# A change to a kernel

A Trainium2 kernel in raw Bass. Each change is traced through the code before it is run; then its result is given, and at the end why.

## The inputs

The reference program's inputs, by name, type and shape:

~~~text
x: float32 [8, 256, 1024]
ctx_4096: float32 [8, 256, 1024]
pos_BxS2: int32 [8, 256]
mask_BxSxS2_ik0: int32 [8, 256, 256]
L0_xattn_Wq: float32 [1024, 4096]
L0_xattn_Wk: float32 [1024, 1024]
L0_xattn_Wv: float32 [1024, 1024]
L0_xattn_Wo: float32 [4096, 1024]
L0_ffn_qweight: int32 [128, 1024]
L0_ffn_qzeros: int32 [8, 128]
L0_ffn_scales: float32 [8, 1024]
L0_ffn_bias: float32 [1024]
~~~

## The kernel

This version passes the check below. Parts that the changes do not touch are left out, as marked.

~~~python
from contextlib import ExitStack
import numpy as np
import concourse.bass as bass
from concourse import mybir
ALU = mybir.AluOpType
ACT = mybir.ActivationFunctionType
F32 = mybir.dt.float32
F32R = mybir.dt.float32r
I32 = mybir.dt.int32
U8 = mybir.dt.uint8
AX = mybir.AxisListType
P = 128
E = 1024
KT = E // P
B, S = 8, 256
H, KVH, D = 32, 8, 128
HD2 = D // 2
HALVES = 2
HB = B // HALVES
HT = HB * S
TT = HT // P
CT = 512
NW = 512
PAIRS = H // 2
# ... lines 25 to 35 left out
M1, M7, M4, M5, M3, M2, M6 = range(7)
# ... lines 37 to 40 left out
D_M1, D_M2, D_M6, D_M7, D_M4, D_M5, D_M3 = range(7)
D_RIGHT = (4, 5, 1, 2, 3, 0, 6)
KS = KT // 2
# ... lines 44 to 52 left out
def build(nc, x, ctx_t, x_tiles, x_pieces, pos, mask, wq, wk, wv, wo, qweight, qzeros, scales, bias, table, ident, out):
# ... lines 54 to 56 left out
    with ExitStack() as stack:
        def sem(name):
            return stack.enter_context(nc.semaphore(name))
        def dram(name, shape):
            return nc.dram_tensor(name, shape, F32, kind="Internal").ap()
        def sb(name, shape, dt):
            return stack.enter_context(nc.sbuf_tensor(name, shape, dt))
        identity = sb("identity", [P, P], F32)
        xring = [sb(f"xring{i}", [P, E], F32) for i in range(2)]
        wraw = [sb(f"wraw{i}", [P, E], F32) for i in range(2)]
# ... lines 67 to 70 left out
        ln_tmp = sb("ln_tmp", [P, 4, 2 * TT], F32)
# ... lines 72 to 75 left out
        ps = stack.enter_context(nc.psum_tensor("ps", [P, 8, NW], F32))
        with ExitStack() as early:
            def sb_ab(name, shape, dt):
                return early.enter_context(nc.sbuf_tensor(name, shape, dt))
# ... lines 80 to 92 left out
        with ExitStack() as late:
            def sb_c(name, shape, dt):
                return late.enter_context(nc.sbuf_tensor(name, shape, dt))
            a_parts = sb_c("a_parts", [P, 2, 2, E], F32R)
            b_parts = sb_c("b_parts", [P, 2, 2, NW], F32R)
            left_c = sb_c("left_c", [P, KS, E], F32)
            rows = sb_c("rows", [P, 16, E], F32)
            turned = sb_c("turned", [P, 8 * E], F32)
            left_b = sb_c("left_b", [P, KS, E], F32)
            left_m = sb_c("left_m", [P, 2, E], F32)
            bias_rows = sb_c("bias_rows", [P, E], F32)
            spare = sb_c("spare", [P, 8, NW], F32)
            xn = sb_c("xn", [P, 4, E], F32)
# ... lines 106 to 136 left out
        rope_half = [rope_tmp, s_buf[:, 0:2 * NW].rearrange("p (a n) -> p a n", a=2)]
# ... lines 138 to 142 left out
        w_raw = [b[:, :].rearrange("p (k d) -> p k d", k=KT) for b in wraw]
        mask_i = o_buf[:, :, :, :, :].bitcast(I32).rearrange("p a b c k -> p a b c k")
        packed, scale_rows = turned[:, 0:E].bitcast(I32), turned[:, E:2 * E]
        zeros_f = turned[:, 2 * E:3 * E].bitcast(I32)
        w_pair = turned[:, 3 * E:5 * E].rearrange("p (h c) -> p h c", h=2)
        w_sums = turned[:, 5 * E:7 * E].rearrange("p (o c) -> p o c", o=4)
# ... lines 149 to 155 stand in the diff
        x_in = [sem(f"x_in{i}") for i in range(4)]
        raw_in = [sem(f"raw_in{i}") for i in range(2)]
        table_in, rope_in = sem("table_in"), [sem(f"rope_in{c}") for c in range(2)]
# ... lines 159 to 189 left out
        left_hi, left_lo = sem("left_hi"), sem("left_lo")
        right_sum, right_hi, right_lo = sem("right_sum"), sem("right_hi"), sem("right_lo")
        step_done, m_done, m_out = sem("step_done"), sem("m_done"), sem("m_out")
        m_spared, m_added = sem("m_spared"), sem("m_added")
        side_in, main_in = [sem(f"side_in{k}") for k in range(KS)], [sem(f"main_in{k}") for k in range(KS)]
        w_made, w_summed, w_stored = sem("w_made"), sem("w_summed"), sem("w_stored")
        y_act, y_turned = sem("y_act"), sem("y_turned")
# ... lines 197 to 203 stand in the diff
        held = sem("held")
        first_in = [sem(f"first_in{i}") for i in range(2)]
        pool_first = sem("pool_first")
        KH = KT // 2
        block = stack.enter_context(nc.Block())
        def products(eng, dst, left, right, ks, first, last):
            for k in ks:
                lh, ll = left(k)
                rh, rl = right(k)
                eng.matmul(dst, lh, rh, start=(k == first), stop=False)
                eng.matmul(dst, lh, rl, start=False, stop=False)
                mm = eng.matmul(dst, ll, rh, start=False, stop=(k == last))
            return mm
        def hold(eng):
            eng.sem_inc(held, 1)
# ... lines 219 to 224 left out
        def row_tile(r):
            tset, half, bb, qt = r // 8, r // 4 % 2, r // 2 % 2, r % 2
# ... lines 227 to 229 left out
        EVEN, ODD = 0, 8
        M_TO = {M1: ((ODD, 1, ALU.add),),
# ... lines 232 to 236 left out
                M6: ((ODD, 1, ALU.add),)}
# ... lines 238 to 245 left out
        STEPS = 7 * PAIRS
        DENSE_AT = (25, 27, 35, 37, 43, 45, 54, 56)
        SUMS_AT = (28, 38, 46, 57)
# ... lines 249 to 257 stand in the diff
            n = (s - STEPS) // KS + 1
# ... lines 259 to 271 stand in the diff
        def turned_block(tset, kt):
            return y_dram[tset, 4 * kt:4 * kt + 4].rearrange("q i a n -> (q i) (a n)")
        @block.sync
        def _(sp):
# ... lines 276 to 287 left out
            def load_head(i, src):
                if i >= 2:
                    sp.wait_ge(w_lo, i - 1)
                sp.dma_start(w_raw[i % 2], src).then_inc(raw_in[i % 2], 16)
            def load_rows(t):
                if t >= 2:
                    sp.wait_ge(ln_chain, 2 * t - 2)
                sp.dma_start(xring[t % 2][:, :], x_rows[t]).then_inc(x_in[t % 2], 16)
# ... lines 296 to 428 left out
            def attention(G, half, first=False, last=False, switch=False):
                g, nh = (0, 1) if switch else (G - half * 8 + 1, half)
                for u8 in range(UPG):
# ... lines 432 to 441 left out
                    if 0 <= j < 2 and not last:
                        src = wq[(2 * (p + 2) + j) % H] if switch else wq[G * 4 + (2 * par + 4 + j - 32 * half)]
# ... lines 444 to 489 left out
            def load_right(s):
# ... lines 491 to 506 left out
                elif m == M5:
                    sp.dma_start(raw[:, 0:NW], wo[p, 1, :, NW:E]).then_inc(right_in[s % 2], 16)
                else:
                    sp.dma_start(raw[:, 0:NW], wo[p, 0, :, 0:NW]).then_inc(right_in[s % 2], 16)
# ... lines 511 to 517 left out
            for s in range(4, STEPS):
# ... lines 519 to 525 left out
                if s < 20:
                    r = (s - 4 + 8) % 16
                    sp.dma_start(rows[:, r, :], x_rows[row_tile(r)]).then_inc(rows_in[r // 8], 16)
# ... lines 529 to 540 left out
                if s - 5 in SUMS_AT:
# ... lines 542 to 544 left out
                    sp.dma_start(w_dram[k, :, 4, :], w_pair[:, 0, 0:NW]).then_inc(w_stored, 16)
                    sp.dma_start(w_dram[k, :, 5:7, :], w_pair[:, 1, :].rearrange("p (o c) -> p o c", o=2)
                                 ).then_inc(w_stored, 16)
                if 93 <= s < 101:
                    sp.wait_ge(y_turned, 8)
                    j, a0 = (s - 93) // 2, (s - 93) % 2 * 2
                    for a in (a0, a0 + 1):
                        store_turned(sp, 0, 2 * j, 2 * j + 2, a, turned_stored[j])
                if s in (97, 99, 101, 103):
# ... lines 554 to 615 stand in the diff
            pe.wait_ge(pool_first, 1)
            for i in range(10):
                pe.matmul(ps[:, BK_T, 0:P], rope_tmp[:, 0, 0:P], rope_tmp[:, 0, 0:P], start=True, stop=True)
            def kv_bank(k):
# ... lines 620 to 624 left out
                return ps[:, BK_KV[k % 4], :]
# ... lines 626 to 638 left out
            def key_unit(k, head):
# ... lines 640 to 642 left out
                products(pe, kv_bank(k), lambda i: [wq_t[:, head % 2, i, l, :] for l in range(2)],
                         lambda i: [act_v[:, l, i, c * CT:(c + 1) * CT] for l in range(2)],
                         range(KT), 0, KT - 1).then_inc(kv_done, 1)
# ... lines 646 to 760 left out
            for m, (j, c) in enumerate(TILES):
# ... lines 762 to 770 left out
                products(pe, ps[:, BK_Q + m % 2, :], lambda k: [wq_t[:, j, k, l, :] for l in range(2)],
                         lambda k: [act_v[:, l, k, c * CT:(c + 1) * CT] for l in range(2)],
                         range(KT), 0, KT - 1).then_inc(q_done, 1)
# ... lines 774 to 780 left out
            def block_step(m, p, s, slot):
                pe.wait_ge(left_lo, s + 1)
                pe.wait_ge(right_lo, s + 1)
# ... lines 784 to 786 left out
                for i in range(8):
                    if begins:
                        if m > 0:
                            pe.wait_ge(m_out, 8 * (m - 1) + i + 1)
# ... lines 791 to 796 left out
                    lh, ll = [a_parts[:, slot, l, i * P:(i + 1) * P] for l in range(2)]
                    rh, rl = [b_parts[:, slot, l, :] for l in range(2)]
                    dst = ps[:, i, :]
                    pe.matmul(dst, lh, rh, start=(begins and not onto), stop=False, skip_group_check=True)
                    pe.matmul(dst, lh, rl, start=False, stop=False, skip_group_check=True)
                    mm = pe.matmul(dst, ll, rh, start=False, stop=ends, skip_group_check=True)
                    if i == 7:
                        mm.then_inc(step_done, 1)
                    elif ends:
                        mm.then_inc(m_done, 1)
            for m in range(7):
                block_step(m, 0, m * PAIRS, 0)
                with pe.Fori(0, 7) as h:
                    block_step(m, None, h * 2 + (m * PAIRS + 1), 1)
# ... lines 811 to 835 stand in the diff
            for s in range(STEPS, END):
                dense_step(s)
        @block.scalar
        def _(act):
            def ring_hi(item):
                act.wait_ge(c_in[item % 2], (item // 2 + 1) * 16)
                if C_WV1 <= item < C_H1 or item >= C_WV0:
                    a = item - (C_WV1 if item < C_H1 else C_WV0)
                    act.wait_ge(kv_done, V_H0_N0 + TT if item < C_H1 else V_H1_N1 + TT)
                    act.activation(wv_parts[:, 2 * a:2 * a + 2, 0, :], cring_wv[item % 2], ACT.Copy).then_inc(c_hi, 1)
# ... lines 846 to 849 left out
                act.activation(act_v[:, 0, :, t * P:(t + 1) * P], cring[item % 2], ACT.Copy).then_inc(c_hi, 1)
            def head_hi(i, count, freed=None):
# ... lines 852 to 854 left out
                act.activation(wq_t[:, i % 2, :, 0, :], w_raw[i % 2], ACT.Copy).then_inc(w_hi, 1)
            def value_hi(k):
# ... lines 857 to 859 left out
                act.activation(kv_out[k % 4][:, 0, :], ps[:, BK_KV[k % 4], :], ACT.Copy).then_inc(kv_hi, 1)
            def store_unit(k):
                act.wait_ge(kv_lo, k + 1)
                src = kv_out[k % 4].bitcast(F32)
                if is_value(k):
                    t = k % TT
                    n = 1 if V_H0_N1 <= k < K_H1 else 0
                    b, kt = (HB if k >= V_H1_N1 else 0) + t // 2, t % 2
                    dst = v_dram[b, :, kt, :, n * NW:(n + 1) * NW]
                else:
                    half, u = (0, k - K_H0) if k < V_H0_N1 else (1, k - K_H1)
                    dst = k_dram[u // 2, half * 2 + u % 2]
                act.dma_start(dst, src).then_inc(kv_stored[k % 4], 16)
            def key_hi(k, count):
                act.wait_ge(k_sum, count)
                act.wait_ge(kv_stored[k % 4], stores_before(k))
                act.activation(kv_out[k % 4][:, 0, :], rope_half[k % 2][:, 0, :], ACT.Copy, scale=SCALE).then_inc(kv_hi, 1)
# ... lines 877 to 954 left out
            def exponents(G, u8):
                par = u8 % 2
                for j in range(2):
                    act.wait_ge(max_done, G * 16 + (2 * u8 + j + 1))
                    for qt in range(2):
                        e = act.activation(probs[:, par, j, qt, :], score_v[:, par, j, qt * S:(qt + 1) * S], ACT.Exp,
                                           bias=neg_max[:, par, j, qt:qt + 1], scale=-1.0,
# ... lines 962 to 1050 left out
            def product_copied(m, n):
# ... lines 1052 to 1057 left out
                for i in range(8):
                    if i < 7:
                        act.wait_ge(m_done, 7 * m + i + 1)
                    else:
                        act.wait_ge(step_done, (m + 1) * PAIRS)
                    act.activation(spare[:, i, :], ps[:, i, :], ACT.Copy).then_inc(m_spared, 1)
            def root(value, first, n):
# ... lines 1065 to 1072 stand in the diff
                if s % PAIRS == 0:
                    two, n = spared(s // PAIRS - 1)
                    if two:
                        product_copied(s // PAIRS - 1, n)
                if s == 88:
                    root(2, 0, 8)
                if s in EVEN_AT:
                    for r in range(8):
                        if EVEN_AT[r] == s:
                            if r >= 4:
# ... lines 1083 to 1128 stand in the diff
            def ring_lo(item):
                dve.wait_ge(c_hi, item + 2)
                if C_WV1 <= item < C_H1 or item >= C_WV0:
                    a = item - (C_WV1 if item < C_H1 else C_WV0)
                    dst, hi, src = (wv_parts[:, 2 * a:2 * a + 2, 1, :], wv_parts[:, 2 * a:2 * a + 2, 0, :],
                                    cring_wv[item % 2])
                else:
                    t = item % TT if item < TT else item - C_H1
                    dst, hi, src = (act_v[:, 1, :, t * P:(t + 1) * P], act_v[:, 0, :, t * P:(t + 1) * P],
                                    cring[item % 2])
                dve.tensor_tensor(dst, src, hi.bitcast(F32), ALU.subtract).then_inc(c_lo, 1)
            def head_lo(i):
                dve.wait_ge(w_hi, i + 1)
                dve.tensor_tensor(wq_t[:, i % 2, :, 1, :], w_raw[i % 2], wq_t[:, i % 2, :, 0, :].bitcast(F32),
                                  ALU.subtract).then_inc(w_lo, 1)
            def value_lo(k):
                dve.wait_ge(kv_hi, k + 1)
                dve.tensor_tensor(kv_out[k % 4][:, 1, :], ps[:, BK_KV[k % 4], :], kv_out[k % 4][:, 0, :].bitcast(F32),
                                  ALU.subtract).then_inc(kv_lo, 1)
# ... lines 1148 to 1163 left out
            def key_lo(k):
                dve.wait_ge(kv_hi, k + 1)
                dve.scalar_tensor_tensor(kv_out[k % 4][:, 1, :], rope_half[k % 2][:, 0, :], SCALE,
                                         kv_out[k % 4][:, 0, :].bitcast(F32), ALU.mult, ALU.subtract).then_inc(kv_lo, 1)
# ... lines 1168 to 1172 left out
            def inverse_std(which, first, n):
                tiles = slice(first, first + n)
                dve.wait_ge(ln_chain, chain[0])
                for t in range(first, first + n):
                    dve.bn_aggr(mean_var[:, t, :], stats[:, t, :, :]).then_inc(ln_chain, 1)
                chain[0] += n
                dve.wait_ge(ln_chain, chain[0])
                dve.tensor_scalar(ln_tmp[:, 0, tiles], mean_var[:, tiles, 1], EPS, None, ALU.add).then_inc(ln_var, 1)
                dve.wait_ge(ln_root, which + 1)
                y, w, v = ln_tmp[:, 2, tiles], ln_tmp[:, 3, tiles], ln_tmp[:, 0, tiles]
                dve.reciprocal(y, ln_tmp[:, 1, tiles]).then_inc(ln_chain, 1)
                dve.wait_ge(ln_chain, chain[0] + 1)
                dve.tensor_tensor(w, y, y, ALU.mult).then_inc(ln_chain, 1)
                dve.wait_ge(ln_chain, chain[0] + 2)
                dve.tensor_tensor(w, w, v, ALU.mult).then_inc(ln_chain, 1)
                dve.wait_ge(ln_chain, chain[0] + 3)
                dve.tensor_scalar(w, w, -0.5, 1.5, ALU.mult, ALU.add).then_inc(ln_chain, 1)
                dve.wait_ge(ln_chain, chain[0] + 4)
                dve.tensor_tensor(inv_std[:, tiles], y, w, ALU.mult).then_inc(ln_ready, 1)
                chain[0] += 4
                dve.wait_ge(ln_ready, which + 1)
# ... lines 1194 to 1325 left out
            def tail_low(u8):
                for kt in range(2):
                    dve.wait_ge(tail_hi, 2 * (u8 - 4) + kt + 1)
                    bank = (BK_Q if u8 < 7 else BK_S[1]) + kt
                    hi, lo = [probs_t[u8 % 2][:, l, :, kt, :] for l in range(2)]
# ... lines 1331 to 1393 left out
            attention(7, 0, switch=True)
            attention(8, 1, fresh_masks=True)
            with dve.Fori(9, 15) as G:
# ... lines 1397 to 1405 stand in the diff
                        dve.wait_ge(m_done, 7 * m + i + 1)
                    else:
                        dve.wait_ge(step_done, (m + 1) * PAIRS)
                    base, n, op = M_TO[m][0]
                    dst = rows[:, base + i, n * NW:(n + 1) * NW]
                    if op == ALU.add:
                        dve.tensor_tensor(dst, ps[:, i, :], dst, ALU.add).then_inc(m_out, 1)
                    else:
                        dve.tensor_tensor(dst, dst, ps[:, i, :], ALU.subtract).then_inc(m_out, 1)
            def product_again(m, i):
                base, n, op = M_TO[m][1]
                dst = rows[:, base + i, n * NW:(n + 1) * NW]
                dve.tensor_tensor(dst, dst, spare[:, i, :], op).then_inc(m_added, 1)
            def dense_full(i):
# ... lines 1420 to 1425 left out
                dve.tensor_tensor(w, w.bitcast(I32), zeros_f, ALU.subtract).then_inc(dq_step, 1)
                dve.wait_ge(dq_step, 2 * i + 2)
                dve.tensor_tensor(w, w, scale_rows, ALU.mult).then_inc(w_made, 1)
            def mean_scaled(first, n):
                tiles = slice(first, first + n)
                dve.tensor_tensor(ln_tmp[:, 0, tiles], mean_var[:, tiles, 0], inv_std[:, tiles], ALU.mult).then_inc(ln_chain, 1)
                chain[0] += 1
# ... lines 1433 to 1439 stand in the diff
            def row_stats(r):
                tile_stats(r, rows[:, r, :])
# ... lines 1442 to 1447 stand in the diff
                    if m == M1:
                        dve.wait_ge(rows_in[1], 8 * 16)
                    if m == M7:
                        dve.wait_ge(rows_in[0], 8 * 16)
                    product_out(m)
# ... lines 1453 to 1470 left out
                if s == 88:
                    inverse_std(1, 0, 8)
                    mean_scaled(0, 8)
                    dve.wait_ge(w_stored, 12 * 16)
                for r in range(8):
                    if EVEN_AT[r] == s:
                        dve.wait_ge(y_act, r + 1)
                        turn_row(xn[:, r % 4, :], r)
                if s in (93, 94):
# ... lines 1480 to 1559 stand in the diff
                for t in range(TT):
                    i = half * TT + t
                    pool.indirect_dma_start(gathered[:, t, :], None, table,
                                            bass.IndirectOffsetOnAxis(ap=idx[:, i:i + 1], axis=0)).then_inc(table_in, 16)
            def rope_sum(tmp, wait, value, done):
                pool.wait_ge(wait, value)
                pool.tensor_tensor(tmp[:, 0, :], tmp[:, 0, :], tmp[:, 1, :], ALU.add).then_inc(done, 1)
# ... lines 1567 to 1578 left out
            def centre_piece(i):
# ... lines 1580 to 1582 left out
                pool.tensor_tensor(x_pair[i % 4], x_pair[i % 4], mean, ALU.subtract).then_inc(x_centred, 1)
            def centre_tile(t):
                pool.wait_ge(x_in[t % 4], (10 if t % 4 < 2 else 2) * 16 + (t // 4 + 1) * 16)
                mean = moments[0][:, 0, t * P:(t + 1) * P].rearrange("p (a t) -> p a t", a=1).broadcast_to([P, KT, P])
                pool.tensor_tensor(x_tile[t % 4], x_tile[t % 4], mean, ALU.subtract).then_inc(x_centred, 1)
            pool.memset(rope_tmp[:, 0, 0:P], 0.0).then_inc(pool_first, 1)
            pool.wait_ge(c_hi, 2)
            pool.tensor_tensor(act_v[:, 1, KH:KT, 0:P], cring[0][:, KH:KT, :], act_v[:, 0, KH:KT, 0:P].bitcast(F32),
                               ALU.subtract).then_inc(pool_first, 1)
# ... lines 1592 to 1607 left out
            def query_lo(tile, m):
                j, c = tile
                pool.wait_ge(q_hi, m + 1)
                pool.tensor_tensor(q_parts[:, c, j, 1, :], rope_tmp[:, 0, :], q_parts[:, c, j, 0, :].bitcast(F32),
                                   ALU.subtract).then_inc(q_lo, 1)
            def turned_lo(G, u8):
                pool.wait_ge(pt_hi, G * UPG + (u8 + 1))
                hi, lo = [probs_t[u8 % 2][:, l, :, :, :].rearrange("p a k n -> p (a k n)") for l in range(2)]
                pool.tensor_tensor(lo, pt_raw[:, u8 % 2, :], hi.bitcast(F32), ALU.subtract).then_inc(pt_lo, 1)
            def combine(q, slot, part, fresh=False):
                a11, a12, a21, a22 = [o_buf[:, slot, a, j, :] for a in range(2) for j in range(2)]
                if part == 0:
# ... lines 1620 to 1622 left out
                    pool.tensor_tensor(s_sums[:, L_M1, :], a11, a22, ALU.add)
                    pool.tensor_tensor(s_sums[:, L_M7, :], a12, a22, ALU.subtract)
                else:
                    pool.tensor_tensor(s_sums[:, L_M5, :], a11, a12, ALU.add)
                    pool.tensor_tensor(s_sums[:, L_M2, :], a21, a22, ALU.add)
# ... lines 1628 to 1636 stand in the diff
                    return
                pool.wait_ge(right_in[s % 2], rights_in(s))
                one, two = wraw[s % 2][:, 0:NW], wraw[s % 2][:, NW:E]
                if m == M4:
                    one, two = two, one
                pool.tensor_tensor(wraw[s % 2][:, 0:NW], one, two, RIGHT_SUMS[m]).then_inc(right_sum, 1)
# ... lines 1643 to 1670 left out
            def weight_sum(k, j):
# ... lines 1672 to 1678 left out
                pool.tensor_tensor(w_sums[:, j, :], one, two, ALU.subtract).then_inc(w_summed, 1)
            def add_bias(r):
                if r == 0:
                    pool.wait_ge(bias_in, 16)
                pool.tensor_tensor(rows[:, r, :], rows[:, r, :], bias_rows[:, :], ALU.add).then_inc(biased, 1)
            right_summed(2)
            for s in range(2, STEPS):
                step_lo(s)
                if s + 1 < STEPS:
# ... lines 1688 to 1691 left out
                for j in range(4):
                    if s - j in SUMS_AT:
                        weight_sum(SUMS_AT.index(s - j), j)
                if s in BIAS_AT:
# ... lines 1696 to 1728 stand in the diff
    x = np.asarray(inputs["x"])
    tiles = x.reshape(HALVES * TT, P, KT, P)[:TT].transpose(0, 3, 2, 1)
    pieces = x.reshape(HALVES, 2, CT, KT // 2, 2, P)[1].transpose(0, 2, 4, 3, 1).reshape(KT, P, 2, CT)
    laid = {**inputs, "x_tiles": tiles, "x_pieces": pieces}
    a = {name: np.asarray(laid[name]) for name in _INS}
    a["ctx_4096"] = a["ctx_4096"].reshape(HALVES * TT, P, KT, P).transpose(0, 3, 2, 1)
    a["pos_BxS2"] = a["pos_BxS2"].reshape(HALVES * TT, P).T
    a["L0_xattn_Wq"] = a["L0_xattn_Wq"].reshape(KT, P, H, D).transpose(2, 1, 0, 3)
    a["L0_xattn_Wk"] = a["L0_xattn_Wk"].reshape(KT, P, KVH, D).transpose(2, 1, 0, 3)
    a["L0_xattn_Wv"] = a["L0_xattn_Wv"].reshape(KT // 2, 2, P, 2, NW).transpose(3, 0, 2, 1, 4)
# ... lines 1739 to 1753 left out
~~~

## The check

Each version is built for the chip and then run in the instruction-level simulator with its race detector on. The run must end, and the outputs must be finite and agree with the reference within bounds. A version can fail by a data race, a semaphore race, a deadlock, NaN or inf, wrong values, a read of memory that it has not written, or a refusal by the build. The simulator fills memory that was never written with NaN and refuses most reads of bytes that still belong to an earlier tile.

## Change 1, to the kernel above

~~~diff
--- before.py
+++ after.py
@@ -149,7 +149,9 @@
         zero_words = turned[:, 7 * E:7 * E + E // NIB].bitcast(I32)
         turned_v = turned[:, :].rearrange("p (k b r i) -> p r k b i", k=KT, b=4, r=8)
         turned_s = turned[:, :].rearrange("p (q n) -> p q n", q=4 * KT)
-        main = [left_m[:, 0, :], left_m[:, 1, :], xring[0][:, :], xring[1][:, :]]
+        a_flat = a_parts[:, :, :, :].rearrange("p s l c -> p (s l c)")
+        second = [left_m[:, k // 2, k % 2 * NW:(k % 2 + 1) * NW] for k in range(KT // 2)]
+        third = [xring[k // 2][:, k % 2 * NW:(k % 2 + 1) * NW] for k in range(KT // 2)]
         ident_in, pos_in, mask_in = sem("ident_in"), sem("pos_in"), sem("mask_in")
         c_in = [sem(f"c_in{i}") for i in range(2)]
         wv_in = [sem(f"wv_in{i}") for i in range(4)]
@@ -197,7 +199,7 @@
         turned_stored = [sem(f"turned_stored{k}") for k in range(KS)]
         ln_less = sem("ln_less")
         right_more = [sem(f"right_more{i}") for i in range(2)]
-        s1_made, left_summed, c_less = sem("s1_made"), sem("left_summed"), sem("c_less")
+        left_half, left_summed = sem("left_half"), sem("left_summed")
         d_copied, d_out, u_added, biased, biased_v = (sem("d_copied"), sem("d_out"), sem("u_added"), sem("biased"),
                                                       sem("biased_v"))
         z_step, dq_step = sem("z_step"), sem("dq_step")
@@ -249,9 +251,30 @@
         STATS_AT = (82, 83, 84, 85, 86, 86, 87, 87)
         EVEN_AT = (89, 89, 90, 90, 91, 91, 92, 92)
         BIAS_AT = (90, 91, 92, 93, 94, 95)
-        END = STEPS + 7 * KS
+        SET = 7 * KS
+        END = STEPS + 2 * SET
         def dense_part(s):
-            return (s - STEPS) // KS, (s - STEPS) % KS
+            return (s - STEPS) // SET, (s - STEPS) % SET // KS, (s - STEPS) % KS
+        def dense_step_of(g, d, k):
+            return STEPS + g * SET + d * KS + k
+        def out_count(g, d, i):
+            return 24 * g + 4 * (d - 1) + i + 1
+        def sum_count(g, d, k):
+            return 16 * g + {D_M6: 0, D_M7: 4, D_M5: 8, D_M3: 12}[d] + k + 1
+        def added_count(g, d, i):
+            return 12 * g + {D_M7: 0, D_M4: 4, D_M5: 8}[d] + i + 1
+        def part_a(s):
+            j = (s - STEPS) % 3
+            return a_flat[:, j * E:(j + 1) * E].rearrange("p (l c) -> p l c", l=2)
+        def part_b(s):
+            j = (s - STEPS) % 3
+            return b_parts[:, j, :, :] if j < 2 else a_flat[:, 3 * E:4 * E].rearrange("p (l c) -> p l c", l=2)
+        def bank_of(d, i):
+            return i + (4 if d in (D_M6, D_M5, D_M3) else 0)
+        def y_half(block, k, low):
+            return block[:, k, :].rearrange("p (a r i) -> p a r i", a=4, r=8)[:, :, (0 if low == 0 else 4):(4 if low == 0 else 8), :]
+        def sum_view(x):
+            return x.rearrange("p (a r i) -> p a r i", a=4, r=4)
         def right_slot(s):
             return wraw[s % 2][:, s // 2 % 2 * NW:(s // 2 % 2 + 1) * NW]
         def right_loaded(s):
@@ -259,13 +282,15 @@
             return (right_in[s % 2], rights_in(STEPS - 2 + s % 2) + n * 16) if s % KS < 2 else (right_more[s % 2], n * 16)
         def dense_left(d, k):
             if d == D_M1:
-                return left_c[:, k, :]
-            return left_b[:, k, :] if d == D_M5 else main[k]
-        def bank_ready(eng, d, i):
-            if i < 7:
-                eng.wait_ge(m_done, 7 * (7 + d) + i + 1)
+                return y_half(left_c, k, 0)
+            if d in (D_M2, D_M4):
+                return y_half(left_b, k, 0 if d == D_M2 else 1)
+            return sum_view(second[k] if d in (D_M6, D_M3) else third[k])
+        def bank_ready(eng, g, d, i):
+            if i < 3:
+                eng.wait_ge(m_done, 49 + 3 * (7 * g + d) + i + 1)
             else:
-                eng.wait_ge(step_done, STEPS + (d + 1) * KS)
+                eng.wait_ge(step_done, dense_step_of(g, d, KS - 1) + 1)
         def store_turned(eng, tset, k0, k1, a, done):
             eng.dma_start(y_dram[tset, 4 * k0:4 * k1, :, a, :].rearrange("q i n -> i q n"),
                           turned_s[32 * a:32 * a + 32, 4 * k0:4 * k1]).then_inc(done, 16)
@@ -554,62 +579,52 @@
                     k = (s - 97) // 2
                     sp.wait_ge(turned_stored[k], 4 * 16)
                     sp.dma_start(left_c[:, k, :], turned_block(0, 2 * k)).then_inc(side_in[k], 16)
+                if 104 <= s < 108:
+                    k = s - 104
+                    sp.dma_start(left_b[:, k, :], turned_block(0, 2 * k + 1)).then_inc(main_in[k], 16)
             def dense_right(s):
-                d, k = dense_part(s)
+                _, d, k = dense_part(s)
                 sp.wait_ge(right_lo, s - 1 if s < STEPS + 2 else s - 3)
                 sp.dma_start(right_slot(s), w_dram[k, :, D_RIGHT[d], :]).then_inc(right_loaded(s)[0], 16)
-            def dense_main(s, tset, kt, free):
-                sp.wait_ge(left_lo, free)
-                sp.dma_start(main[s % KS], turned_block(tset, kt)).then_inc(main_in[s % KS], 16)
-            def dense_left_in(s):
-                d, k = dense_part(s)
-                if d == D_M2:
-                    dense_main(s, 0, 2 * k + 1, s - 3)
-                elif d == D_M6:
-                    sp.wait_ge(turned_stored[k], 8 * 16)
-                    dense_main(s, 1, 2 * k, s - 3)
-                    sp.dma_start(left_b[:, k, :], turned_block(1, 2 * k + 1)).then_inc(side_in[k], 16)
-                elif d == D_M7:
-                    dense_main(s, 1, 2 * k, s - 3)
-                elif d == D_M4:
-                    dense_main(s, 1, 2 * k + 1, s - 3)
-                elif d == D_M3:
-                    dense_main(s, 0, 2 * k + 1, s - 7)
             def store_half(r, n):
                 sp.dma_start(o_rows[row_tile(r)][:, n * NW:(n + 1) * NW], rows[:, r, n * NW:(n + 1) * NW]
                              ).then_inc(out_stored, 16)
             sp.wait_ge(w_stored, 12 * 16)
             for s in (STEPS, STEPS + 2, STEPS + 1):
                 dense_right(s)
+            def store_out(g, d, i):
+                sp.wait_ge(d_out, out_count(g, d, i))
+                store_half(8 * g + i + (4 if d in (D_M4, D_M5) else 0), 1 if d in (D_M5, D_M3) else 0)
             for s in range(STEPS, END):
-                d, k = dense_part(s)
-                if s + 2 < END:
-                    dense_left_in(s + 2)
+                g, d, k = dense_part(s)
+                x = s - STEPS
                 if s + 3 < END:
                     dense_right(s + 3)
-                if s == STEPS + KS + 1:
-                    sp.wait_ge(y_turned, 16)
-                    for j in range(2):
-                        for a in range(2):
-                            store_turned(sp, 1, 2 * j, 2 * j + 2, a, turned_stored[j])
-                elif s in (STEPS + KS + 2, STEPS + KS + 3):
-                    j = s - STEPS - KS
-                    for a in range(4):
+                if 15 <= x < 23:
+                    if x == 15:
+                        sp.wait_ge(y_turned, 16)
+                    j, a0 = (x - 15) // 2, (x - 15) % 2 * 2
+                    for a in (a0, a0 + 1):
                         store_turned(sp, 1, 2 * j, 2 * j + 2, a, turned_stored[j])
-                if d == D_M4:
-                    for i in (2 * k, 2 * k + 1):
-                        sp.wait_ge(d_out, i + 1)
-                        store_half(i, 0)
-                if d == D_M3:
-                    for i in (2 * k, 2 * k + 1):
-                        sp.wait_ge(d_out, 24 + i + 1)
-                        store_half(8 + i, 0)
-            for i in range(8):
-                sp.wait_ge(d_out, 32 + i + 1)
-                store_half(8 + i, 1)
-            for i in range(8):
-                sp.wait_ge(d_out, 40 + i + 1)
-                store_half(i, 1)
+                if 22 <= x < 26:
+                    sp.wait_ge(turned_stored[x - 22], 8 * 16)
+                    sp.wait_ge(left_summed, sum_count(0, D_M5, x - 22))
+                    sp.dma_start(left_c[:, x - 22, :], turned_block(1, 2 * (x - 22))).then_inc(side_in[x - 22], 16)
+                if 26 <= x < 30:
+                    sp.wait_ge(left_summed, sum_count(0, D_M3, x - 26))
+                    sp.dma_start(left_b[:, x - 26, :], turned_block(1, 2 * (x - 26) + 1)).then_inc(main_in[x - 26], 16)
+                if k >= 2:
+                    for i in (2 * k - 4, 2 * k - 3):
+                        if d == D_M6:
+                            store_out(g, D_M2, i)
+                        elif d == D_M5:
+                            store_out(g, D_M4, i)
+                        elif d == D_M3:
+                            store_out(g, D_M5, i)
+                        elif d == D_M1 and g == 1:
+                            store_out(0, D_M3, i)
+            for i in range(4):
+                store_out(1, D_M3, i)
             sp.wait_ge(out_stored, 32 * 16)
         @block.tensor
         def _(pe):
@@ -811,25 +826,29 @@
                     block_step(m, None, h * 2 + (m * PAIRS + 2), 0)
                 block_step(m, PAIRS - 1, m * PAIRS + PAIRS - 1, 1)
             def dense_step(s):
-                d, k = dense_part(s)
+                g, d, k = dense_part(s)
                 pe.wait_ge(left_lo, s + 1)
                 pe.wait_ge(right_lo, s + 1)
                 onto = d in (D_M2, D_M4, D_M3)
-                for i in range(8):
+                for i in range(4):
                     if k == 0:
-                        if d == D_M1:
-                            pe.wait_ge(m_out, 48 + i + 1)
-                        elif d == D_M2:
-                            pe.wait_ge(d_copied, i + 1)
+                        if d == D_M2:
+                            pe.wait_ge(d_copied, 4 * g + i + 1)
+                        elif g == 0 and d in (D_M1, D_M6):
+                            pe.wait_ge(m_out, 48 + bank_of(d, i) + 1)
+                        elif d == D_M1:
+                            pe.wait_ge(d_out, out_count(0, D_M4, i))
+                        elif d == D_M6:
+                            pe.wait_ge(d_out, out_count(0, D_M3, i))
                         else:
-                            pe.wait_ge(d_out, 8 * (d - 2) + i + 1)
-                    lh, ll = [a_parts[:, s % 2, l, i * P:(i + 1) * P] for l in range(2)]
-                    rh, rl = [b_parts[:, s % 2, l, :] for l in range(2)]
-                    dst = ps[:, i, :]
+                            pe.wait_ge(d_out, out_count(g, {D_M7: D_M2, D_M4: D_M7, D_M5: D_M6, D_M3: D_M5}[d], i))
+                    lh, ll = [part_a(s)[:, l, i * P:(i + 1) * P] for l in range(2)]
+                    rh, rl = [part_b(s)[:, l, :] for l in range(2)]
+                    dst = ps[:, bank_of(d, i), :]
                     pe.matmul(dst, lh, rh, start=(k == 0 and not onto), stop=False, skip_group_check=True)
                     pe.matmul(dst, lh, rl, start=False, stop=False, skip_group_check=True)
                     mm = pe.matmul(dst, ll, rh, start=False, stop=(k == KS - 1), skip_group_check=True)
-                    if i == 7:
+                    if i == 3:
                         mm.then_inc(step_done, 1)
                     elif k == KS - 1:
                         mm.then_inc(m_done, 1)
@@ -1065,8 +1084,11 @@
                 act.wait_ge(ln_var, value)
                 act.activation(ln_tmp[:, 1, first:first + n], ln_tmp[:, 0, first:first + n], ACT.Sqrt).then_inc(ln_root, 1)
             def row_scaled(dst, r):
-                act.wait_ge(ln_less, max(r // 4, 1))
-                act.activation(dst, rows[:, r, :], ACT.Identity, bias=ln_tmp[:, 3, r:r + 1],
+                src = rows[:, r, :]
+                if r >= 8:
+                    dst, src = dst.rearrange("p (k c) -> p k c", k=KT), src.rearrange("p (c k) -> p k c", k=KT)
+                act.wait_ge(ln_less, r // 8 + 1)
+                act.activation(dst, src, ACT.Identity, bias=ln_tmp[:, 3, r:r + 1],
                                scale=inv_std[:, r:r + 1]).then_inc(y_act, 1)
             for s in range(2, STEPS):
                 step_hi(s)
@@ -1083,46 +1105,32 @@
                                 act.wait_ge(y_turned, r - 3)
                             row_scaled(xn[:, r % 4, :], r)
             def dense_hi(s):
-                d, k = dense_part(s)
-                act.wait_ge(step_done, s - 1)
+                g, d, k = dense_part(s)
+                act.wait_ge(step_done, (STEPS - 1, STEPS, STEPS)[s - STEPS] if s < STEPS + 3 else s - 2)
                 act.wait_ge(*right_loaded(s))
-                act.activation(b_parts[:, s % 2, 0, :], right_slot(s), ACT.Copy).then_inc(right_hi, 1)
+                act.activation(part_b(s)[:, 0, :], right_slot(s), ACT.Copy).then_inc(right_hi, 1)
                 if d == D_M1:
-                    act.wait_ge(side_in[k], 16)
+                    act.wait_ge(side_in[k], 16 * g + 16)
                 elif d in (D_M2, D_M4):
-                    act.wait_ge(main_in[k], (1 if d == D_M2 else 4) * 16)
-                elif d == D_M5:
-                    act.wait_ge(s1_made, k + 1)
+                    act.wait_ge(main_in[k], 16 * g + 16)
                 else:
-                    act.wait_ge(left_summed, (0, 0, 0, KS, 0, 0, 2 * KS)[d] + k + 1)
-                act.activation(a_parts[:, s % 2, 0, :].rearrange("p (r a i) -> p a r i", r=8, a=4),
-                               dense_left(d, k).rearrange("p (a r i) -> p a r i", r=8, a=4), ACT.Copy).then_inc(left_hi, 1)
+                    act.wait_ge(left_summed, sum_count(g, d, k))
+                act.activation(part_a(s)[:, 0, :].rearrange("p (r a i) -> p a r i", r=4, a=4), dense_left(d, k), ACT.Copy
+                               ).then_inc(left_hi, 1)
             for s in range(STEPS, END):
+                g, d, k = dense_part(s)
                 dense_hi(s)
-                if s == STEPS + 1:
-                    root(3, 8, 4)
-                    act.wait_ge(y_turned, 8)
-                if s == STEPS + 2:
-                    for r in range(8, 11):
-                        row_scaled(xn[:, r % 4, :], r)
-                    root(4, 12, 4)
-                if s == STEPS + 3:
-                    row_scaled(xn[:, 3, :], 11)
-                    for r in range(12, 14):
-                        row_scaled(left_b[:, r % 4, :], r)
-                if s == STEPS + 4:
-                    for r in range(14, 16):
-                        row_scaled(left_b[:, r % 4, :], r)
-                if s == STEPS + KS + 1:
-                    act.wait_ge(y_turned, 16)
-                    for j in range(2):
-                        for a in range(2, 4):
-                            store_turned(act, 1, 2 * j, 2 * j + 2, a, turned_stored[j])
-                if s == STEPS + KS:
+                if d == D_M2 and k == 1:
                     act.wait_ge(m_added, 32)
-                    for i in range(8):
-                        bank_ready(act, D_M1, i)
-                        act.activation(spare[:, i, :], ps[:, i, :], ACT.Copy).then_inc(d_copied, 1)
+                    for i in range(4):
+                        bank_ready(act, g, D_M1, i)
+                        act.activation(spare[:, 4 * g + i, :], ps[:, bank_of(D_M1, i), :], ACT.Copy).then_inc(d_copied, 1)
+                if s == STEPS + 5:
+                    root(3, 8, 8)
+                if STEPS + 6 <= s < STEPS + 14:
+                    r = 8 + s - STEPS - 6
+                    act.wait_ge(y_turned, 8 if r < 12 else r - 3)
+                    row_scaled(xn[:, r % 4, :], r)
         @block.vector
         def _(dve):
             chain = [0]
@@ -1397,9 +1405,9 @@
                 attention(G, 1)
             attention(15, 1, last=True)
             out_copy(15, UPG - 1)
-            def product_out(m):
+            def product_out(m, banks=range(8)):
                 two, before = spared(m)
-                for i in range(8):
+                for i in banks:
                     if two:
                         dve.wait_ge(m_spared, 8 * before + i + 1)
                     elif i < 7:
@@ -1433,7 +1441,8 @@
                 dve.wait_ge(ln_chain, chain[0])
                 dve.tensor_scalar(ln_tmp[:, 3, tiles], ln_tmp[:, 0, tiles], -1.0, None, ALU.mult).then_inc(ln_less, 1)
             def turn_row(src, r):
-                dve.transpose(turned_v[:, r % 8], src.rearrange("p (b i k) -> p k b i", b=4, k=KT)).then_inc(y_turned, 1)
+                src = src.rearrange("p (b i k) -> p k b i", b=4, k=KT) if r < 8 else src.rearrange("p (k b i) -> p k b i", k=KT, b=4)
+                dve.transpose(turned_v[:, r % 8], src).then_inc(y_turned, 1)
             def row_biased(r):
                 dve.wait_ge(bias_in, 16)
                 dve.tensor_tensor(rows[:, r, :], rows[:, r, :], bias_rows[:, :], ALU.add).then_inc(biased_v, 1)
@@ -1442,6 +1451,45 @@
             def half_stats(r, n):
                 dve.bn_stats(stats[:, r, n, :], rows[:, r, n * NW:(n + 1) * NW]).then_inc(ln_chain, 1)
                 chain[0] += 1
+            def dense_sum(g, d, k):
+                if d == D_M6:
+                    dve.wait_ge(side_in[k], 16 * g + 16)
+                    dve.wait_ge(main_in[k], 16 * g + 16)
+                    if g > 0:
+                        dve.wait_ge(left_lo, dense_step_of(g - 1, D_M3, k) + 1)
+                    dve.tensor_tensor(sum_view(second[k]), y_half(left_c, k, 1), y_half(left_b, k, 1), ALU.add
+                                      ).then_inc(left_half, 1)
+                    dve.wait_ge(left_half, 4 * g + k + 1)
+                    dve.tensor_tensor(sum_view(second[k]), sum_view(second[k]), y_half(left_c, k, 0), ALU.subtract
+                                      ).then_inc(left_summed, 1)
+                elif d == D_M7:
+                    dve.wait_ge(left_lo, dense_step_of(g - 1, D_M5, k) + 1 if g > 0 else STEPS)
+                    dve.tensor_tensor(sum_view(third[k]), y_half(left_c, k, 0), y_half(left_c, k, 1), ALU.subtract
+                                      ).then_inc(left_summed, 1)
+                elif d == D_M5:
+                    dve.wait_ge(left_lo, dense_step_of(g, D_M7, k) + 1)
+                    dve.tensor_tensor(sum_view(third[k]), y_half(left_c, k, 1), y_half(left_b, k, 1), ALU.add
+                                      ).then_inc(left_summed, 1)
+                elif d == D_M3:
+                    dve.wait_ge(left_lo, dense_step_of(g, D_M6, k) + 1)
+                    dve.tensor_tensor(sum_view(second[k]), y_half(left_b, k, 0), sum_view(second[k]), ALU.subtract
+                                      ).then_inc(left_summed, 1)
+            def dense_out(g, d):
+                for i in range(4):
+                    bank_ready(dve, g, d, i)
+                    low, high = rows[:, 8 * g + i, :], rows[:, 8 * g + 4 + i, :]
+                    if d == D_M6:
+                        dve.wait_ge(d_copied, 4 * g + i + 1)
+                        dst = spare[:, 4 * g + i, :]
+                    elif d == D_M2:
+                        dve.wait_ge(biased, 6 * g + i + 1)
+                        dst = low[:, 0:NW]
+                    else:
+                        if d == D_M5:
+                            dve.wait_ge(d_out, out_count(g, D_M7, i))
+                        dve.wait_ge(u_added, added_count(g, {D_M7: D_M7, D_M4: D_M4, D_M5: D_M7, D_M3: D_M5}[d], i))
+                        dst = low[:, NW:E] if d == D_M3 else high[:, 0:NW] if d == D_M4 else high[:, NW:E]
+                    dve.tensor_tensor(dst, ps[:, bank_of(d, i), :], dst, ALU.add).then_inc(d_out, 1)
             for s in range(2, STEPS):
                 if s % PAIRS == 1 and s > PAIRS:
                     m = s // PAIRS - 1
@@ -1480,80 +1528,38 @@
                     row_biased(s - 87)
                 if 102 <= s < 110:
                     half_stats(8 + s - 102, 0)
+                if s >= STEPS - KS:
+                    dense_sum(0, D_M6, s - STEPS + KS)
             def dense_lo(s):
-                d, k = dense_part(s)
+                g, d, k = dense_part(s)
                 dve.wait_ge(left_hi, s + 1)
-                hi, lo = [a_parts[:, s % 2, l, :].rearrange("p (r a i) -> p a r i", r=8, a=4) for l in range(2)]
-                dve.tensor_tensor(lo, dense_left(d, k).rearrange("p (a r i) -> p a r i", r=8, a=4), hi.bitcast(F32),
-                                  ALU.subtract).then_inc(left_lo, 1)
-            def dense_sum(s):
-                d, k = dense_part(s)
-                if d == D_M6:
-                    dve.wait_ge(s1_made, k + 1)
-                    dve.tensor_tensor(main[k], left_b[:, k, :], left_c[:, k, :], ALU.subtract).then_inc(left_summed, 1)
-                elif d == D_M7:
-                    dve.wait_ge(main_in[k], 3 * 16)
-                    dve.tensor_tensor(main[k], left_c[:, k, :], main[k], ALU.subtract).then_inc(left_summed, 1)
-                elif d == D_M5:
-                    dve.tensor_tensor(left_c[:, k, :], left_c[:, k, :], left_b[:, k, :], ALU.subtract).then_inc(c_less, 1)
-                elif d == D_M3:
-                    dve.wait_ge(c_less, k + 1)
-                    dve.wait_ge(main_in[k], 5 * 16)
-                    dve.tensor_tensor(main[k], main[k], left_c[:, k, :], ALU.add).then_inc(left_summed, 1)
-            def dense_out(d):
-                for i in range(8):
-                    bank_ready(dve, d, i)
-                    if d == D_M6:
-                        dve.wait_ge(d_copied, i + 1)
-                        dst = spare[:, i, :]
-                    elif d == D_M2:
-                        if i < 6:
-                            dve.wait_ge(biased, i + 1)
-                        else:
-                            dve.wait_ge(biased_v, i - 5)
-                        dst = rows[:, EVEN + i, 0:NW]
-                    elif d == D_M3:
-                        dve.wait_ge(u_added, 16 + i + 1)
-                        dst = rows[:, EVEN + i, NW:E]
-                    elif d == D_M4:
-                        dve.wait_ge(u_added, 8 + i + 1)
-                        dst = rows[:, ODD + i, 0:NW]
-                    else:
-                        dve.wait_ge(u_added, i + 1)
-                        dst = rows[:, ODD + i, NW:E]
-                    dve.tensor_tensor(dst, ps[:, i, :], dst, ALU.add).then_inc(d_out, 1)
+                hi, lo = [part_a(s)[:, l, :].rearrange("p (r a i) -> p a r i", r=4, a=4) for l in range(2)]
+                dve.tensor_tensor(lo, dense_left(d, k), hi.bitcast(F32), ALU.subtract).then_inc(left_lo, 1)
             for s in range(STEPS, END):
-                d, k = dense_part(s)
-                if k == 1:
-                    if d > D_M2:
-                        dense_out(d - 1)
+                g, d, k = dense_part(s)
+                x = s - STEPS
                 dense_lo(s)
-                if s + 1 < END:
-                    dense_sum(s + 1)
-                if s == STEPS:
-                    product_out(M6)
-                    for r in range(8, 12):
-                        dve.wait_ge(m_out, 48 + r - 8 + 1)
-                        half_stats(r, 1)
-                elif s == STEPS + 1:
-                    inverse_std(2, 8, 4)
-                    mean_scaled(8, 4)
-                elif s == STEPS + 2:
-                    for r in range(12, 16):
-                        dve.wait_ge(m_out, 48 + r - 8 + 1)
-                        half_stats(r, 1)
-                    inverse_std(3, 12, 4)
-                    mean_scaled(12, 4)
+                if s + 2 < END and s + 2 >= STEPS + 2 * KS + KS:
+                    dense_sum(*dense_part(s + 2))
+                if x < 2:
+                    product_out(M6, range(4 * x, 4 * x + 4))
+                for r in ((), (), (8, 9, 10), (11, 12, 13), (14, 15))[x] if x < 5 else ():
+                    dve.wait_ge(m_out, 48 + r - 8 + 1)
+                    half_stats(r, 1)
+                if x == 5:
+                    inverse_std(2, 8, 8)
+                    mean_scaled(8, 8)
                     for j in range(KS):
                         dve.wait_ge(turned_stored[j], 4 * 16)
-                if STEPS + 2 <= s < STEPS + 5:
-                    for r in ((8,), (9, 10, 11), (12, 13, 14, 15))[s - STEPS - 2]:
-                        dve.wait_ge(y_act, r + 1)
-                        turn_row(xn[:, r % 4, :] if r < 12 else left_b[:, r % 4, :], r)
-                elif s in (STEPS + 6, STEPS + 7):
-                    for r in (2 * (s - STEPS), 2 * (s - STEPS) + 1):
-                        row_biased(r)
-            dense_out(D_M3)
+                if 7 <= x < 15:
+                    r = 8 + x - 7
+                    dve.wait_ge(y_act, r + 1)
+                    turn_row(xn[:, r % 4, :], r)
+                if k == 1 and s >= STEPS + 2 * KS and d != D_M2:
+                    dense_out(g if d > D_M1 else g - 1, d - 1 if d > D_M1 else D_M3)
+                if 28 <= x < 32:
+                    row_biased(12 + x - 28)
+            dense_out(1, D_M3)
         @block.gpsimd
         def _(pool):
             def gather(half):
@@ -1628,9 +1634,8 @@
                     pool.tensor_tensor(s_sums[:, L_M6, :], a21, a11, ALU.subtract).then_inc(comb_done, 1)
             def step_lo(s):
                 pool.wait_ge(right_hi, s + 1)
-                src = wraw[s % 2][:, 0:NW] if s < STEPS else right_slot(s)
-                pool.tensor_tensor(b_parts[:, s % 2, 1, :], src, b_parts[:, s % 2, 0, :].bitcast(F32),
-                                  ALU.subtract).then_inc(right_lo, 1)
+                src, dst = (wraw[s % 2][:, 0:NW], b_parts[:, s % 2, :, :]) if s < STEPS else (right_slot(s), part_b(s))
+                pool.tensor_tensor(dst[:, 1, :], src, dst[:, 0, :].bitcast(F32), ALU.subtract).then_inc(right_lo, 1)
             def right_summed(s):
                 m = s // PAIRS
                 if m not in RIGHT_SUMS:
@@ -1696,33 +1701,24 @@
                     r = BIAS_AT.index(s)
                     pool.wait_ge(y_act, r + 1)
                     add_bias(r)
-            def first_sum(k):
-                pool.wait_ge(main_in[k], 2 * 16)
-                pool.wait_ge(side_in[k], 32)
-                pool.tensor_tensor(left_b[:, k, :], left_b[:, k, :], main[k], ALU.add).then_inc(s1_made, 1)
-            def add_second(i, dst):
-                pool.wait_ge(d_out, 8 + i + 1)
-                pool.tensor_tensor(dst, dst, spare[:, i, :], ALU.add).then_inc(u_added, 1)
+            def add_second(g, d, i):
+                dst = rows[:, 8 * g + i + (0 if d == D_M5 else 4), :]
+                pool.wait_ge(d_out, out_count(g, D_M6, i))
+                dst = dst[:, 0:NW] if d == D_M4 else dst[:, NW:E]
+                pool.tensor_tensor(dst, dst, spare[:, 4 * g + i, :], ALU.add).then_inc(u_added, 1)
             for s in range(STEPS, END):
-                d, k = dense_part(s)
+                g, d, k = dense_part(s)
+                x = s - STEPS
                 step_lo(s)
-                if STEPS + 2 <= s < STEPS + 6:
-                    pool.wait_ge(y_act, 8 + s - STEPS - 1)
-                    add_bias(8 + s - STEPS - 2)
-                elif STEPS + 6 <= s < STEPS + 10:
-                    first_sum(s - STEPS - 6)
-                elif d == D_M7:
-                    if k == 0:
-                        pool.wait_ge(biased, 10)
-                        pool.wait_ge(biased_v, 6)
-                    for i in (2 * k, 2 * k + 1):
-                        add_second(i, rows[:, ODD + i, NW:E])
-                elif d == D_M4:
-                    for i in (2 * k, 2 * k + 1):
-                        add_second(i, rows[:, ODD + i, 0:NW])
-                elif d == D_M5:
-                    for i in (2 * k, 2 * k + 1):
-                        add_second(i, rows[:, EVEN + i, NW:E])
+                if x in (7, 9, 28, 30):
+                    r = 8 + (7, 9, 28, 30).index(x)
+                    pool.wait_ge(y_act, r + 1)
+                    add_bias(r)
+                if d in (D_M7, D_M4, D_M5):
+                    if d == D_M7 and k == 0:
+                        pool.wait_ge(biased, 6 + 4 * g)
+                        pool.wait_ge(biased_v, 2 + 4 * g)
+                    add_second(g, d, k)
 _INS = ["x", "ctx_4096", "x_tiles", "x_pieces", "pos_BxS2", "mask_BxSxS2_ik0", "L0_xattn_Wq", "L0_xattn_Wk", "L0_xattn_Wv",
         "L0_xattn_Wo", "L0_ffn_qweight", "L0_ffn_qzeros", "L0_ffn_scales", "L0_ffn_bias"]
 def laid_out(inputs):
~~~

### Trace

Step 1. Hunks in order.
- Buffers: `main` is replaced by `a_flat` (all of `a_parts`, 4E elements), `second` (four NW pieces of `left_m`) and `third` (four NW pieces of `xring`).
- Semaphores: `s1_made` and `c_less` go; `left_half` comes.
- Helpers: SET=28, END=168, `dense_part` returns (g,d,k); count helpers, `part_a`, `part_b`, `bank_of`, `y_half`.
- `dense_left` and `bank_ready` use row halves and four banks.
- SP: `left_b` loads at s=104..107, `left_c`/`left_b` reloads at x=22..29 (x=s-112), stores moved.
- PE: four banks per step, new waits.
- ACT: `row_scaled` permutes for r>=8, one root of 8, copies of four banks.
- DVE: `product_out(banks)`, `turn_row`, `dense_sum`, `dense_out`.
- Pool: `step_lo` target, `add_second`, bias at x=7,9,28,30.

Step 2. Do the operand slots survive the change from two to three? x=0 takes a_flat 0:E and `b_parts[:,0]`, last read by step 110; ACT waits step_done 111. x=1 takes E:2E (step 110) and `b_parts[:,1]` (step 111) and waits 112. x=2 takes 2E:3E and 3E:4E, both step 111's, and waits 112. From x=3 the wait is s-2, so 115 waits 113: step 112 has left slot 0. DVE and Pool follow through `left_hi` and `right_hi`. Each part is [P,2,512] and i<4 covers it.

Step 3. Do the shapes fit? `y_half` gives [P,4,4,32], `sum_view` the same, and `part_a` hi rearranged with r=4, a=4 the same. The stored order is (r a i), so matmul i reads row tile i or 4+i. ACT and DVE operands stay in SBUF with three free dims.

Step 4. Is the algebra right? With A11, A21 the halves of `left_c` and A12, A22 those of `left_b`: M6 takes A21+A22-A11, M7 A11-A21, M5 A21+A22, M3 A12 minus `second`. The removed code formed the same four operands, and `D_RIGHT` is untouched. Banks: M2 adds onto M1 and M4 onto M7 in 0-3, M3 onto M5 in 4-7. `spare` becomes M1+M6. High right gets M7+U+M5, high left M7+M4+U, low right M5+M3+U. The signs agree with the old additions.

Step 5. Do PSUM accesses collide? The Trainium skill's PSUM page makes a bank and quadrant shared by two engines at once an error. DVE reads M2 (0-3) at x=9 while PE runs M6 in 4-7, whose banks wait m_out 53..56. Step 128 (M4) waits per bank for d_out of M7, step 136 (M3) for d_out of M5, and step 116 for `d_copied`. For g=1, M1 waits the d_out of (0,M4), M6 that of (0,M3). `product_out(M6, 4..7)` at x=1 touches only 4-7 while PE holds 0-3. First matmuls that are not `onto` use start=True; the others add where the previous product set the bits.

Step 6. Counts. The main loop leaves m_done at 49; each d adds three, so `49 + 3 * (7 * g + d) + i + 1` fits; bank 3 uses step_done. d_out is 4 for each of M2..M3, 24 per g, in the call order M2,M6,M7,M4,M5,M3. left_summed is 16 per g: DVE at s=108..111 makes 1..4, then s+2=124..127 gives 5..8, 132..135 gives 9..12, 136..139 gives 13..16. u_added is 12 per g. biased: six from `BIAS_AT`, then rows 8..11 give 7..10; `6 * g + i + 1` for g=1 is 7..10. biased_v: 2, then 6 after x=31.

Step 7. Can the engines wait in a ring? At x=5 ACT does dense_hi(117), then copies M1 after step 115, whose left_lo 116 DVE gave at x=3, then `root(3, 8, 8)` on ln_var 3, which DVE sends before it waits ln_root 3. PE step 116 then gets `d_copied`. Pool at x=12 waits d_out 5, which DVE gives at x=13; DVE's dense_lo(125) needs a right block loaded by SP at x=10 and step 122 done, neither needing Pool's x=12 work beyond step_lo. M6's last step 123 needs right_lo 124, given at Pool x=11. At x=17 DVE reads M7 after step 127 and u_added 4, given at Pool x=15. ACT's dense_hi(129) needs step 126, and dense_hi(131) needs step 128, which DVE has released by x=17. The same spacing recurs each four steps. No ring.

Step 8. Are reloads early? `left_c[k]` is reloaded at x=22+k after left_summed 9+k, the M5 sum, its last reader; M7's and M1's reads precede it through left_lo. `left_b[k]` waits 13+k. Does that cover M4's reads at steps 128+k? The M3 sum at x=22 follows dense_lo(134), which waits left_hi 135; ACT gave that after step_done 132, and PE step 131 waited left_lo 132. Covered. `turned_stored[k]` 128 needs all eight stores, four issued at s=93..100 and four at x=15..22; k=3's last come at x=22 and it loads at x=25.

Step 9. Are `second` and `third` free when rewritten? `second`, g=1: wait for (0,M3,k)+1. M3's in-place sum waits M6's left_lo. `third`: M5 waits M7's left_lo, g=1 M7 waits M5's; the first write waits left_lo 112. The first write to `second` at s=108 waits only `side_in` and `main_in`; whether a main-loop step reads `left_m` that late is in lines left out. Likewise prior uses of `left_b` at s=104: the printed lines show none. Its source y_dram blocks are stored: block 2k+1 is in `turned_stored[k]`, waited on at s=97+2k.

Step 10. Layer norm of rows 8..15. Stats 1 come at x=2..4 after m_out; ln_less reaches 2 at x=5, and r//8+1 is 2. ACT writes dst[k*128+c]=src[c*8+k]; `turn_row` reads (k b i) with c=(b i): equal to the old (b i k). r=12 waits y_turned 9, which is row 8's turn, freeing xn[0]. DVE turns row 8 at x=7 after `turned_stored` 64. SP's tset 1 stores wait y_turned 16, reached at x=14.

Step 11. Rows and stores. Bias on row 8 waits y_act 9. Rows 12..15 are biased by DVE at x=28..31, after y_act 16 at x=14; Pool waits biased 10 and biased_v 6 at x=40. DVE's M5 waits M7's d_out and u_added. Stores: M2 at x=10,11, M4 at 22,23, M5 at 26,27, M3 at 30,31, then g=1 and the tail: 32 in all, each after its final d_out.

Step 12. No fault is found. The riskiest new access is the reload of `left_b[:, x - 26, :]`, closed by `sp.wait_ge(left_summed, sum_count(0, D_M3, x - 26))` and the chain of step 8. The remaining doubt is unseen uses of `left_m` and `left_b` late in the main loop. The forecast is that it passes.

Verdict before the run: it passes the check (chance of passing: 82 in 100).

### Result

The version passed the check. It also gave the right result on a Trainium2 chip.

## Why change 1 passed

A near version failed with a data race:

~~~text
RaceCondition: Single-core race (core 0)
WRITE(b_parts) without proper synchronization with prior op READ(b_parts) which is PE instruction #9671, but this WRITE is only synchronized with PE instructions through #9652.
Prior Instruction I-6719 :  PE Matmult out=[dt.float32@ps_set+3072:[[4096, 128], [1, 512]]] in=[dt.float32r@b_parts_set+1024:[[2048, 128], [1, 512]], dt.float32r@a_parts_set+2816:[[4096, 128], [1, 128]]] start_tensor_calc=False stop_tensor_calc=False tile_size=(128, 128) tile_position=(0, 0) 
[cut]
~~~

From that version to this one:

~~~diff
--- before.py
+++ after.py
@@ -265,8 +265,8 @@
             return 12 * g + {D_M7: 0, D_M4: 4, D_M5: 8}[d] + i + 1
         def part_a(s):
-            j = s % 3
+            j = (s - STEPS) % 3
             return a_flat[:, j * E:(j + 1) * E].rearrange("p (l c) -> p l c", l=2)
         def part_b(s):
-            j = s % 3
+            j = (s - STEPS) % 3
             return b_parts[:, j, :, :] if j < 2 else a_flat[:, 3 * E:4 * E].rearrange("p (l c) -> p l c", l=2)
         def bank_of(d, i):
~~~

The riskiest place is the hand-over at `s` = 112 from two operand slots to three. The main loop's last step, 111, reads `b_parts[:, 1]` and the second half of `a_flat`, yet `dense_hi(112)` waits only for `STEPS - 1` = 111 finished steps, that is steps 0 to 110.

The line that keeps this right is `j = (s - STEPS) % 3`. Step 112 gets slot 0: `b_parts[:, 0]` and `a_flat` 0:E, both last read by step 110. Steps 113 and 114 touch memory of step 111 and wait for 112; from step 115 the wait is `s - 2`, which covers the step three before.

In the near version `s % 3` is 1 at `s` = 112, so `part_b` gave `b_parts[:, 1]` while step 111 could still be reading it. The message fits. `b_parts_set+1024` is slot 1, high part; `a_parts_set+2816` is 2048 + 768, slot 1, row block 6; `ps_set+3072` is bank 6. That is the 19th matmul of its step, and 9652 + 19 = 9671, so the ordered prefix likely ends with step 110. The write is likely step 112's `part_b` copy; the message does not print it. The rule, that a write must be ordered after earlier reads, comes from the message.

The trace in hindsight. The forecast was right. Step 2 decided it: it paired each of steps 112 to 114 with the last reader of its slot and with the wait, 111, 112 and 112. Its numbers recount correctly, and the near version broke that pairing: it wrote slot 1 of `b_parts` under the wait for 111, where step 2 has slot 1 under the wait for 112.



Step 9 left open whether the main loop still uses `left_m` when `second` is first written at `s` = 108, and whether earlier uses of `left_b` matter; both rested on left-out lines. The pass shows that the checker found no race there. Step 7's "same spacing recurs" was argued for sample trips only; the run ended, so no deadlock arises.

To carry over. When a loop that alternates two operand slots hands over to one that rotates three over the same memory, index the rotation from the hand-over step and match each of the first steps' slots, operand by operand, to its last reader and to the wait before the write.
